# A change to a kernel

A Trainium2 kernel in Tile. Each change is traced through the code before it is run; then its result is given, and at the end why.

## The kernel

This version passes the check below.

~~~python
from contextlib import ExitStack
import concourse.bass as bass
import concourse.tile as tile
from concourse import mybir
from concourse.masks import make_block_diagonal, make_identity
from concourse._compat import with_exitstack
F32 = mybir.dt.float32
AF = mybir.ActivationFunctionType
ALU = mybir.AluOpType
AX = mybir.AxisListType
PSUM = bass.MemoryType.PSUM
HEADS = 8
EPS = 1e-5
UR = 4
BR = 12
PE_CHUNK = 3
PE_BANDS = (1, 3, 5, 6, 7)
DMA_TAPS = (1, 2)
@with_exitstack
def tile_restormer_block(
    ctx: ExitStack,
    tc: tile.TileContext,
    x: bass.AP,
    ln1_w: bass.AP,
    ln1_b: bass.AP,
    wq: bass.AP,
    wk: bass.AP,
    wv: bass.AP,
    wp: bass.AP,
    ln2_w: bass.AP,
    ln2_b: bass.AP,
    w_in: bass.AP,
    w_dw: bass.AP,
    w_out: bass.AP,
    out: bass.AP,
):
    nc = tc.nc
    B, C, H, W = x.shape
    P = 128
    HID = w_in.shape[0]
    NCH = HID // P
    NB, NU, UPB = H // BR, H // UR, BR // UR
    UT = UR * W
    TPU = UT // P
    NTOK = H * W
    HP, WP = H + 2, W + 2
    D = C // HEADS
    assert C == P and UT % P == 0 and H % BR == 0 and NCH == 4
    xv = x.rearrange("b c h w -> b c (h w)")
    ov = out.rearrange("b c h w -> b c (h w)")
    const = ctx.enter_context(tc.tile_pool(name="const", bufs=1))
    xpool = ctx.enter_context(tc.tile_pool(name="xpool", bufs=6))
    x1pool = ctx.enter_context(tc.tile_pool(name="x1pool", bufs=3))
    p_tr = ctx.enter_context(tc.tile_pool(name="p_tr", bufs=3, space=PSUM))
    p_h = ctx.enter_context(tc.tile_pool(name="p_h", bufs=2, space=PSUM))
    p_o = ctx.enter_context(tc.tile_pool(name="p_o", bufs=2, space=PSUM))
    p_g = ctx.enter_context(tc.tile_pool(name="p_g", bufs=1, space=PSUM))
    xbs, x1s = {}, {}
    def load_band(i, b):
        t = x1pool.tile([P, BR * W], F32, tag="x1", name=f"x1_{i}_{b}")
        nc.sync.dma_start(out=t, in_=xv[i, :, b * BR * W : (b + 1) * BR * W])
        x1s[i, b] = t
    def load_residual(i, b):
        t = xpool.tile([P, BR * W], F32, tag="xb", name=f"xb_{i}_{b}")
        nc.sync.dma_start(out=t, in_=xv[i, :, b * BR * W : (b + 1) * BR * W])
        xbs[i, b] = t
    ident = const.tile([P, P], F32, name="ident")
    make_identity(nc, ident)
    blocks = const.tile([P, P], F32, name="blocks")
    make_block_diagonal(nc, blocks, D)
    ones = const.tile([P, 1], F32, name="ones")
    nc.gpsimd.memset(ones, 1.0)
    mhalf = const.tile([P, 4], F32, name="mhalf")
    nc.gpsimd.memset(mhalf, -0.5)
    def column(v, name):
        t = const.tile([P, 1], F32, name=name)
        nc.scalar.dma_start(out=t, in_=v.rearrange("(c o) -> c o", o=1))
        return t
    w1, b1 = column(ln1_w, "w1"), column(ln1_b, "b1")
    w2, b2 = column(ln2_w, "w2"), column(ln2_b, "b2")
    wv_sb = const.tile([P, P], F32, name="wv_sb")
    nc.scalar.dma_start(out=wv_sb, in_=wv)
    dw = const.tile([P, NCH, 9], F32, name="dw")
    nc.scalar.dma_start(out=dw, in_=w_dw.rearrange("(n p) o kh kw -> p n (o kh kw)", p=P))
    wqkT = const.tile([P, 2 * P], F32, name="wqkT")
    cqk = const.tile([1, 2 * P], F32, name="cqk")
    wpT = const.tile([P, P], F32, name="wpT")
    winT = const.tile([P, NCH, P], F32, name="winT")
    woutT = const.tile([P, NCH, P], F32, name="woutT")
    comp = const.tile([P, 9, P], F32, name="comp")
    for b in range(2):
        load_band(0, b)
    with tc.tile_pool(name="setup", bufs=1) as sp, tc.tile_pool(name="setup2", bufs=2) as sp2:
        wqk_sb = sp.tile([P, 2, P], F32, name="wqk_sb")
        nc.scalar.dma_start(out=wqk_sb[:, 0, :], in_=wq)
        nc.scalar.dma_start(out=wqk_sb[:, 1, :], in_=wk)
        wp_sb = sp.tile([P, P], F32, name="wp_sb")
        nc.scalar.dma_start(out=wp_sb, in_=wp)
        win_sb = sp.tile([P, NCH, P], F32, name="win_sb")
        nc.scalar.dma_start(out=win_sb, in_=w_in.rearrange("(n p) c kh kw -> p n (c kh kw)", p=P))
        wout_sb = sp.tile([P, HID], F32, name="wout_sb")
        nc.scalar.dma_start(out=wout_sb, in_=w_out.rearrange("c j kh kw -> c (j kh kw)"))
        def transposed(dst, src):
            pt = p_tr.tile([P, P], F32, tag="tr", name="pt")
            nc.tensor.transpose(pt, src, ident)
            nc.vector.tensor_copy(dst, pt)
        wqkT0 = sp.tile([P, 2 * P], F32, name="wqkT0")
        for z in range(2):
            transposed(wqkT0[:, z * P : (z + 1) * P], wqk_sb[:, z, :])
        nc.vector.tensor_scalar(wqkT, wqkT0, w1, None, ALU.mult)
        pc = p_tr.tile([1, 2 * P], F32, tag="tr", name="pc")
        nc.tensor.matmul(pc, lhsT=b1, rhs=wqkT0, start=True, stop=True)
        nc.vector.tensor_copy(cqk, pc)
        transposed(wpT, wp_sb)
        for n in range(NCH):
            transposed(winT[:, n, :], win_sb[:, n, :])
            transposed(woutT[:, n, :], wout_sb[:, n * P : (n + 1) * P])
        for t in range(9):
            wt = sp2.tile([P, P], F32, tag="wt", name="wt")
            nc.vector.tensor_scalar(
                wt, win_sb[:, PE_CHUNK, :], dw[:, PE_CHUNK, t : t + 1], None, ALU.mult
            )
            transposed(comp[:, t, :], wt)
    pad = ctx.enter_context(tc.tile_pool(name="pad", bufs=1))
    xns = [pad.tile([P, HP, WP], F32, tag=f"xn{k}", name=f"xn{k}") for k in range(min(B, 2))]
    for xn in xns:
        nc.gpsimd.memset(xn[:, 0, :], 0.0)
        nc.gpsimd.memset(xn[:, HP - 1, :], 0.0)
        nc.gpsimd.memset(xn[:, 1 : HP - 1, 0:1], 0.0)
        nc.gpsimd.memset(xn[:, 1 : HP - 1, WP - 1 : WP], 0.0)
    small = ctx.enter_context(tc.tile_pool(name="small", bufs=4))
    xhp = ctx.enter_context(tc.tile_pool(name="xhp", bufs=3))
    att = ctx.enter_context(tc.tile_pool(name="att", bufs=1))
    keep = ctx.enter_context(tc.tile_pool(name="keep", bufs=2))
    h1p = ctx.enter_context(tc.tile_pool(name="h1p", bufs=3))
    prp = ctx.enter_context(tc.tile_pool(name="prp", bufs=3))
    h3p = ctx.enter_context(tc.tile_pool(name="h3p", bufs=2 * NCH))
    def interior(i, u):
        return xns[i % 2][:, 1 + u * UR : 1 + (u + 1) * UR, 1 : 1 + W]
    def rows(t):
        return t.rearrange("p (r w) -> p r w", w=W)
    def x_unit(i, u, of=xbs):
        b, s = divmod(u, UPB)
        return of[i, b][:, s * UT : (s + 1) * UT]
    def normalised(xt, name):
        pT = p_tr.tile([P, TPU, P], F32, tag="tr", name=f"pT_{name}")
        for j in range(TPU):
            nc.tensor.transpose(pT[:, j, :], xt[:, j * P : (j + 1) * P], ident)
        st = small.tile([P, TPU, 6], F32, tag="st", name=f"st_{name}")
        mv = small.tile([P, TPU, 2], F32, tag="mv", name=f"mv_{name}")
        for j in range(TPU):
            nc.vector.bn_stats(st[:, j, :], pT[:, j, :])
            nc.vector.bn_aggr(mv[:, j, :], st[:, j, :])
        ve = small.tile([P, TPU], F32, tag="ve", name=f"ve_{name}")
        nc.vector.tensor_scalar(ve, mv[:, :, 1], EPS, None, ALU.add)
        rstd = small.tile([P, TPU], F32, tag="rstd", name=f"rstd_{name}")
        nc.gpsimd.tensor_tensor(rstd, ve, mhalf[:, :TPU], ALU.pow)
        nb = small.tile([P, TPU], F32, tag="nb", name=f"nb_{name}")
        nc.vector.scalar_tensor_tensor(nb, mv[:, :, 0], -1.0, rstd, ALU.mult, ALU.mult)
        zT = xhp.tile([P, TPU, P], F32, tag="zT", name=f"zT_{name}")
        for j in range(TPU):
            nc.scalar.activation(
                zT[:, j, :], pT[:, j, :], AF.Identity,
                bias=nb[:, j : j + 1], scale=rstd[:, j : j + 1],
            )
        pB = p_tr.tile([P, UT], F32, tag="tr", name=f"pB_{name}")
        for j in range(TPU):
            nc.tensor.transpose(pB[:, j * P : (j + 1) * P], zT[:, j, :], ident)
        return zT, pB
    grams, sums, mats = {}, {}, {}
    def ln1_unit(i, u):
        if u == 0:
            grams[i] = p_g.tile([P, P], F32, tag="g", name=f"g_{i}")
            sums[i] = keep.tile([P, NU], F32, tag="sums", name=f"sums_{i}")
        zT, pB = normalised(x_unit(i, u, x1s), f"a{i}_{u}")
        for j in range(TPU):
            nc.tensor.matmul(
                grams[i], lhsT=zT[:, j, :], rhs=zT[:, j, :],
                start=(u == 0 and j == 0), stop=(u == NU - 1 and j == TPU - 1),
            )
        nc.scalar.activation(
            interior(i, u), rows(pB), AF.Identity, accum_out=sums[i][:, u : u + 1]
        )
    def attention(i):
        places = dict(gsb="ma", kq="ma", em="ma", y="ma", e="mb", a="mb", mT="mb")
        def sb(shape, tag, pool=att):
            return pool.tile(shape, F32, tag=places.get(tag, tag), name=f"{tag}_{i}")
        def ps(shape, tag):
            return p_tr.tile(shape, F32, tag="tr", name=f"{tag}_{i}")
        s = sb([P, 1], "s")
        nc.vector.tensor_reduce(s, sums[i], AX.X, ALU.add)
        g = sb([P, P], "gsb")
        nc.vector.tensor_copy(g, grams[i])
        ps_s = ps([1, P], "ps_s")
        nc.tensor.matmul(ps_s, lhsT=s, rhs=ident, start=True, stop=True)
        srow = sb([1, P], "srow")
        nc.vector.tensor_copy(srow, ps_s)
        ps_u = ps([P, 2 * P], "ps_u")
        nc.tensor.matmul(ps_u, lhsT=g, rhs=wqkT, start=True, stop=False)
        nc.tensor.matmul(ps_u, lhsT=srow, rhs=cqk, start=False, stop=True)
        u = sb([P, 2 * P], "u")
        nc.vector.tensor_copy(u, ps_u)
        ps_r = ps([1, 2 * P], "ps_r")
        nc.tensor.matmul(ps_r, lhsT=s, rhs=wqkT, start=True, stop=True)
        srqk = sb([1, 2 * P], "srqk")
        nc.vector.scalar_tensor_tensor(srqk, cqk, float(NTOK), ps_r, ALU.mult, ALU.add)
        prod = sb([P, 2 * P], "prod")
        nc.vector.tensor_mul(prod, u, wqkT)
        prow = sb([1, 2 * P], "prow")
        nc.vector.tensor_mul(prow, srqk, cqk)
        ps_n = ps([P, 2], "ps_n")
        for z in range(2):
            zs = slice(z * P, (z + 1) * P)
            nc.tensor.matmul(ps_n[:, z : z + 1], lhsT=prod[:, zs], rhs=ones, start=True, stop=False)
            nc.tensor.matmul(
                ps_n[:, z : z + 1], lhsT=prow[:, zs], rhs=ones[0:1, :], start=False, stop=True
            )
        n2 = sb([P, 2], "n2")
        nc.vector.tensor_scalar(n2, ps_n, 1e-24, None, ALU.max)
        rn = sb([P, 2], "rn")
        nc.gpsimd.tensor_tensor(rn, n2, mhalf[:, :2], ALU.pow)
        rq = sb([P, 1], "rq")
        nc.vector.tensor_scalar(rq, rn[:, 0:1], float(D) ** -0.5, None, ALU.mult)
        ps_kq = ps([P, P], "ps_kq")
        nc.tensor.matmul(ps_kq, lhsT=u[:, P:], rhs=wqkT[:, :P], start=True, stop=False)
        nc.tensor.matmul(ps_kq, lhsT=srqk[:, P:], rhs=cqk[:, :P], start=False, stop=True)
        kq = sb([P, P], "kq")
        nc.vector.tensor_scalar(kq, ps_kq, rn[:, 1:2], None, ALU.mult)
        ps_qk = ps([P, P], "ps_qk")
        nc.tensor.transpose(ps_qk, kq, ident)
        e = sb([P, P], "e")
        nc.scalar.activation(e, ps_qk, AF.Exp, scale=rq)
        em = sb([P, P], "em")
        nc.vector.tensor_mul(em, e, blocks)
        den = sb([P, 1], "den")
        nc.vector.tensor_reduce(den, em, AX.X, ALU.add)
        rden = sb([P, 1], "rden")
        nc.vector.reciprocal(rden, den)
        a = sb([P, P], "a")
        nc.vector.tensor_scalar(a, em, rden, None, ALU.mult)
        ps_y = ps([P, P], "ps_y")
        nc.tensor.matmul(ps_y, lhsT=a, rhs=wpT, start=True, stop=True)
        y = sb([P, P], "y")
        nc.vector.tensor_copy(y, ps_y)
        ps_m = ps([P, P], "ps_m")
        nc.tensor.matmul(ps_m, lhsT=wv_sb, rhs=y, start=True, stop=True)
        mT = sb([P, P], "mT")
        nc.vector.tensor_copy(mT, ps_m)
        mwT = sb([P, P], "mwT", keep)
        nc.vector.tensor_scalar(mwT, ps_m, w1, None, ALU.mult)
        ps_d = ps([P, 1], "ps_d")
        nc.tensor.matmul(ps_d, lhsT=mT, rhs=b1, start=True, stop=True)
        d = sb([P, 1], "d", keep)
        nc.vector.tensor_copy(d, ps_d)
        mats[i] = mwT, d
    def ln2_unit(i, u):
        mwT, d = mats[i]
        pm = p_h.tile([P, UT], F32, tag="h", name=f"pm_{i}_{u}")
        nc.tensor.matmul(rows(pm), lhsT=mwT, rhs=interior(i, u), start=True, stop=True)
        xt = x_unit(i, u)
        nc.vector.scalar_tensor_tensor(xt, pm, d, xt, ALU.add, ALU.add)
        _, pB = normalised(xt, f"b{i}_{u}")
        nc.scalar.activation(interior(i, u), rows(pB), AF.Identity, bias=b2, scale=w2)
    def composite(g):
        return g % NB in PE_BANDS
    def prepare(g, n, job):
        i, b = divmod(g, NB)
        xn, r0 = xns[i % 2], b * BR
        h1 = job["h1"] = h1p.tile([P, BR + 2, WP], F32, tag="h1", name=f"h1_{g}_{n}")
        for r in range(0, BR + 2, 5):
            k = min(5, BR + 2 - r)
            ph = p_h.tile([P, k, WP], F32, tag="h", name=f"ph_{g}_{n}_{r}")
            nc.tensor.matmul(
                ph, lhsT=winT[:, n, :], rhs=xn[:, r0 + r : r0 + r + k, :], start=True, stop=True
            )
            nc.scalar.copy(h1[:, r : r + k, :], ph)
        h3 = job["h3"] = h3p.tile([P, BR, W], F32, tag="h3", name=f"h3_{g}_{n}")
        h3s[g, n] = h3
        nc.scalar.activation(h3, h1[:, 0:BR, 0:W], AF.Copy, scale=dw[:, n, 0:1])
    def tap(n, job, t):
        dy, dx = divmod(t, 3)
        nc.vector.scalar_tensor_tensor(
            job["h3"], job["h1"][:, dy : dy + BR, dx : dx + W], dw[:, n, t : t + 1], job["h3"],
            ALU.mult, ALU.add,
        )
    def product(g, n, job, t):
        dy, dx = divmod(t, 3)
        pr = prp.tile([P, BR, W], F32, tag="pr", name=f"pr_{g}_{n}_{t}")
        nc.scalar.activation(
            pr, job["h1"][:, dy : dy + BR, dx : dx + W], AF.Copy, scale=dw[:, n, t : t + 1]
        )
        job.setdefault("pr", []).append(pr)
    def add_products(job):
        for pr in job["pr"][1:]:
            nc.gpsimd.dma_start(out=job["pr"][0], in_=pr, accum_op=ALU.add)
    def add_to_taps(job):
        nc.gpsimd.dma_start(out=job["h3"], in_=job["pr"][0], accum_op=ALU.add)
    def gelu(job):
        nc.scalar.activation(job["h3"], job["h3"], AF.Gelu)
    h3s = {}
    def by_matmuls(g, s):
        i, b = divmod(g, NB)
        xn = xns[i % 2]
        if s == 0:
            h3s[g, PE_CHUNK] = h3p.tile([P, BR, W], F32, tag="h3", name=f"h3_{g}_{PE_CHUNK}")
        h3 = h3s[g, PE_CHUNK]
        pc = p_h.tile([P, UR, W], F32, tag="h", name=f"pc_{g}_{s}")
        for t in range(9):
            dy, dx = divmod(t, 3)
            r = b * BR + s * UR + dy
            nc.tensor.matmul(
                pc, lhsT=comp[:, t, :], rhs=xn[:, r : r + UR, dx : dx + W],
                start=(t == 0), stop=(t == 8),
            )
        nc.scalar.activation(h3[:, s * UR : (s + 1) * UR, :], pc, AF.Gelu)
    def ffn_out(g, s):
        i, b = divmod(g, NB)
        po = p_o.tile([P, UT], F32, tag="o", name=f"po_{g}_{s}")
        for n in range(NCH):
            nc.tensor.matmul(
                rows(po), lhsT=woutT[:, n, :], rhs=h3s[g, n][:, s * UR : (s + 1) * UR, :],
                start=(n == 0), stop=(n == NCH - 1),
            )
        xt = x_unit(i, s + b * UPB)
        nc.vector.tensor_add(xt, po, xt)
        if s == UPB - 1:
            nc.sync.dma_start(out=ov[i, :, b * BR * W : (b + 1) * BR * W], in_=xbs[i, b])
    NG = B * NB
    jobs, first = [], []
    for g in range(NG):
        first.append(len(jobs))
        jobs += [(g, n) for n in range(NCH) if not (composite(g) and n == PE_CHUNK)]
    first += [len(jobs), len(jobs) + 3]
    for g in range(3):
        first.append(first[-1] + 3)
    places = []
    def at(when, work):
        places.append((when, len(places), work))
    def spread(start, end, works):
        for k, w in enumerate(works):
            at(start + (end - start) * k / len(works), w)
    taps_left = [t for t in range(1, 9) if t not in DMA_TAPS]
    for j, (g, n) in enumerate(jobs):
        job = {}
        at(j - 1, lambda g=g, n=n, job=job: prepare(g, n, job))
        for k, t in enumerate(taps_left):
            at(j + k / len(taps_left), lambda n=n, job=job, t=t: tap(n, job, t))
        for k, t in enumerate(DMA_TAPS):
            at(j + 0.4 * k, lambda g=g, n=n, job=job, t=t: product(g, n, job, t))
        at(j + 0.9, lambda job=job: add_products(job))
        at(j + 1.1, lambda job=job: add_to_taps(job))
        at(j + 1.9, lambda job=job: gelu(job))
    for g in range(NG):
        start, end = first[g], first[g + 1]
        if composite(g):
            spread(start, end, [lambda g=g, s=s: by_matmuls(g, s) for s in range(UPB)])
        spread(end + 1.2, end + 4.2, [lambda g=g, s=s: ffn_out(g, s) for s in range(UPB)])
        i, b = divmod(g, NB)
        if g >= 2:
            due = first[g - 1] - 1.7
            early = first[g - 2] - 1.7
            at(early - 3, lambda i=i, b=b: load_residual(i, b))
            units = range(b * UPB, (b + 1) * UPB)
            spread(early, due, [lambda i=i, u=u: ln2_unit(i, u) for u in units])
        if b == 0 and i + 1 < B:
            begin, done = first[g] - 0.5, first[g + 6] - 4.7
            for u in range(NU):
                when = begin + (done - begin) * u / NU
                if u % UPB == 0:
                    at(when - 2, lambda i=i, u=u: load_band(i + 1, u // UPB))
                at(when, lambda i=i, u=u: ln1_unit(i + 1, u))
            at(done, lambda i=i: attention(i + 1))
    for u in range(NU):
        if u % UPB == 0 and u // UPB + 2 < NB:
            load_band(0, u // UPB + 2)
        ln1_unit(0, u)
    attention(0)
    load_residual(0, 0)
    load_residual(0, 1)
    for u in range(2 * UPB):
        ln2_unit(0, u)
    for _, _, work in sorted(places, key=lambda p: p[:2]):
        work()
_INS = ['x', 'L0_conv_ln1_w', 'L0_conv_ln1_b', 'L0_conv_wq', 'L0_conv_wk', 'L0_conv_wv', 'L0_conv_wp',
        'L0_conv_ln2_w', 'L0_conv_ln2_b', 'L0_conv_w_in', 'L0_conv_w_dw', 'L0_conv_w_out']
def kernel(**inputs):
    import numpy as _np
    import concourse.bacc as _bacc
    import concourse.tile as _tile
    from concourse import mybir as _mybir
    from concourse.bass_utils import run_bass_kernel_spmd as _run
    nc = _bacc.Bacc("TRN2", target_bir_lowering=False, num_devices=1)
    arrays, args = {}, []
    for name in _INS:
        a = _np.ascontiguousarray(inputs[name])
        arrays[f"in_{name}_dram"] = a
        args.append(nc.dram_tensor(f"in_{name}_dram", a.shape, _mybir.dt.from_np(a.dtype), kind="ExternalInput").ap())
    args.append(nc.dram_tensor("out_0_dram", inputs["x"].shape, _mybir.dt.float32, kind="ExternalOutput").ap())
    with _tile.TileContext(nc) as tc:
        tile_restormer_block(tc, *args)
    r = _run(nc, [arrays], core_ids=[0])
    return r.results[0]["out_0_dram"]
~~~

## The check

Each version is built for the chip and then run in the instruction-level simulator with its race detector on. The run must end, and the outputs must be finite and agree with the reference within bounds. A version can fail by a data race, a semaphore race, a deadlock, NaN or inf, wrong values, a read of memory that it has not written, or a refusal by the build. The simulator fills memory that was never written with NaN and refuses most reads of bytes that still belong to an earlier tile. Tile gives a tile its slot at its first write; tiles of one tag take their slots in the order in which the code first writes them, while other ready work may be reordered; a deadlock over slots is found when the kernel is built. The race detector takes semaphore waits and drains, with what follows from them, as order. Queue order serves between TensorE's matmuls and transposes, except in the row-tile case below; on another engine it does not order a compute instruction's write after an earlier compute instruction's read, whatever the distance. It also counts as data races, when nothing orders them, two engines on one PSUM bank and 32-partition quadrant, reads included; two matmuls from different row tiles of one tiling mode into one bank and quadrant; and two Pool instructions in which different Q7 cores both read or both write the same 16 partitions, the cores being counted from each operand's start partition. A wait on an engine's compute instruction covers its earlier compute instructions. Most reads of SBUF or PSUM bytes last written under another tensor's name are refused, padding included.

## Change 1, to the kernel above

~~~diff
--- before.py
+++ after.py
@@ -16,6 +16,10 @@
 PE_CHUNK = 3
 PE_BANDS = (1, 3, 5, 6, 7)
 DMA_TAPS = (1, 2)
+BU = 2
+ATT = 2.2
+GAP = 0.8
+LEAD = 3.0
 @with_exitstack
 def tile_restormer_block(
     ctx: ExitStack,
@@ -52,8 +56,9 @@
     xpool = ctx.enter_context(tc.tile_pool(name="xpool", bufs=6))
     x1pool = ctx.enter_context(tc.tile_pool(name="x1pool", bufs=3))
     p_tr = ctx.enter_context(tc.tile_pool(name="p_tr", bufs=3, space=PSUM))
+    p_b = ctx.enter_context(tc.tile_pool(name="p_b", bufs=1, space=PSUM))
     p_h = ctx.enter_context(tc.tile_pool(name="p_h", bufs=2, space=PSUM))
-    p_o = ctx.enter_context(tc.tile_pool(name="p_o", bufs=2, space=PSUM))
+    p_o = ctx.enter_context(tc.tile_pool(name="p_o", bufs=1, space=PSUM))
     p_g = ctx.enter_context(tc.tile_pool(name="p_g", bufs=1, space=PSUM))
     xbs, x1s = {}, {}
     def load_band(i, b):
@@ -70,7 +75,7 @@
     make_block_diagonal(nc, blocks, D)
     ones = const.tile([P, 1], F32, name="ones")
     nc.gpsimd.memset(ones, 1.0)
-    mhalf = const.tile([P, 4], F32, name="mhalf")
+    mhalf = const.tile([P, BU * TPU], F32, name="mhalf")
     nc.gpsimd.memset(mhalf, -0.5)
     def column(v, name):
         t = const.tile([P, 1], F32, name=name)
@@ -88,8 +93,6 @@
     winT = const.tile([P, NCH, P], F32, name="winT")
     woutT = const.tile([P, NCH, P], F32, name="woutT")
     comp = const.tile([P, 9, P], F32, name="comp")
-    for b in range(2):
-        load_band(0, b)
     with tc.tile_pool(name="setup", bufs=1) as sp, tc.tile_pool(name="setup2", bufs=2) as sp2:
         wqk_sb = sp.tile([P, 2, P], F32, name="wqk_sb")
         nc.scalar.dma_start(out=wqk_sb[:, 0, :], in_=wq)
@@ -139,165 +142,241 @@
         return xns[i % 2][:, 1 + u * UR : 1 + (u + 1) * UR, 1 : 1 + W]
     def rows(t):
         return t.rearrange("p (r w) -> p r w", w=W)
-    def x_unit(i, u, of=xbs):
+    def x_unit(i, u, of):
         b, s = divmod(u, UPB)
         return of[i, b][:, s * UT : (s + 1) * UT]
-    def normalised(xt, name):
-        pT = p_tr.tile([P, TPU, P], F32, tag="tr", name=f"pT_{name}")
-        for j in range(TPU):
-            nc.tensor.transpose(pT[:, j, :], xt[:, j * P : (j + 1) * P], ident)
-        st = small.tile([P, TPU, 6], F32, tag="st", name=f"st_{name}")
-        mv = small.tile([P, TPU, 2], F32, tag="mv", name=f"mv_{name}")
-        for j in range(TPU):
-            nc.vector.bn_stats(st[:, j, :], pT[:, j, :])
-            nc.vector.bn_aggr(mv[:, j, :], st[:, j, :])
-        ve = small.tile([P, TPU], F32, tag="ve", name=f"ve_{name}")
-        nc.vector.tensor_scalar(ve, mv[:, :, 1], EPS, None, ALU.add)
-        rstd = small.tile([P, TPU], F32, tag="rstd", name=f"rstd_{name}")
-        nc.gpsimd.tensor_tensor(rstd, ve, mhalf[:, :TPU], ALU.pow)
-        nb = small.tile([P, TPU], F32, tag="nb", name=f"nb_{name}")
-        nc.vector.scalar_tensor_tensor(nb, mv[:, :, 0], -1.0, rstd, ALU.mult, ALU.mult)
-        zT = xhp.tile([P, TPU, P], F32, tag="zT", name=f"zT_{name}")
-        for j in range(TPU):
-            nc.scalar.activation(
-                zT[:, j, :], pT[:, j, :], AF.Identity,
-                bias=nb[:, j : j + 1], scale=rstd[:, j : j + 1],
-            )
-        pB = p_tr.tile([P, UT], F32, tag="tr", name=f"pB_{name}")
-        for j in range(TPU):
-            nc.tensor.transpose(pB[:, j * P : (j + 1) * P], zT[:, j, :], ident)
-        return zT, pB
     grams, sums, mats = {}, {}, {}
-    def ln1_unit(i, u):
-        if u == 0:
-            grams[i] = p_g.tile([P, P], F32, tag="g", name=f"g_{i}")
-            sums[i] = keep.tile([P, NU], F32, tag="sums", name=f"sums_{i}")
-        zT, pB = normalised(x_unit(i, u, x1s), f"a{i}_{u}")
-        for j in range(TPU):
-            nc.tensor.matmul(
-                grams[i], lhsT=zT[:, j, :], rhs=zT[:, j, :],
-                start=(u == 0 and j == 0), stop=(u == NU - 1 and j == TPU - 1),
-            )
-        nc.scalar.activation(
-            interior(i, u), rows(pB), AF.Identity, accum_out=sums[i][:, u : u + 1]
-        )
-    def attention(i):
-        places = dict(gsb="ma", kq="ma", em="ma", y="ma", e="mb", a="mb", mT="mb")
+    places = []
+    def at(when, work):
+        places.append((when, len(places), work))
+    def spread(start, end, works):
+        for k, w in enumerate(works):
+            at(start + (end - start) * k / len(works), w)
+    def norm_batch(s, i, k, second):
+        us = range(k * BU, (k + 1) * BU)
+        name = f"{'b' if second else 'a'}{i}_{k}"
+        of = xbs if second else x1s
+        d = {}
+        def begin():
+            d["st"] = small.tile([P, BU * TPU, 6], F32, tag="st", name=f"st_{name}")
+        def mix(u):
+            mwT, bias = mats[i]
+            pm = p_h.tile([P, UT], F32, tag="h", name=f"pm_{i}_{u}")
+            nc.tensor.matmul(rows(pm), lhsT=mwT, rhs=interior(i, u), start=True, stop=True)
+            d["pm", u] = pm, bias
+        def residual(u):
+            pm, bias = d.pop(("pm", u))
+            xt = x_unit(i, u, of)
+            nc.vector.scalar_tensor_tensor(xt, pm, bias, xt, ALU.add, ALU.add)
+        def forth(u):
+            pT = d["pT", u] = p_tr.tile([P, TPU, P], F32, tag="tr", name=f"pT_{name}_{u}")
+            xt = x_unit(i, u, of)
+            for j in range(TPU):
+                nc.tensor.transpose(pT[:, j, :], xt[:, j * P : (j + 1) * P], ident)
+        def stats(u):
+            for j in range(TPU):
+                nc.vector.bn_stats(d["st"][:, (u - us[0]) * TPU + j, :], d["pT", u][:, j, :])
+        def moments():
+            st, n = d["st"], BU * TPU
+            m2 = d["m2"] = small.tile([P, n], F32, tag="m2", name=f"m2_{name}")
+            dm = small.tile([P, n], F32, tag="dm", name=f"dm_{name}")
+            q = small.tile([P, n], F32, tag="q", name=f"q_{name}")
+            ve = d["ve"] = small.tile([P, n], F32, tag="ve", name=f"ve_{name}")
+            nc.vector.tensor_tensor(dm, st[:, :, 1], st[:, :, 4], ALU.subtract)
+            nc.vector.scalar_tensor_tensor(
+                q, st[:, :, 2], C * EPS, st[:, :, 5], ALU.add, ALU.add
+            )
+            nc.vector.tensor_tensor(m2, st[:, :, 1], st[:, :, 4], ALU.add)
+            nc.vector.scalar_tensor_tensor(dm, dm, 0.25, dm, ALU.mult, ALU.mult)
+            nc.vector.scalar_tensor_tensor(ve, q, 1.0 / C, dm, ALU.mult, ALU.add)
+        def power():
+            n = BU * TPU
+            rstd = d["rstd"] = small.tile([P, n], F32, tag="rstd", name=f"rstd_{name}")
+            nc.gpsimd.tensor_tensor(rstd, d["ve"], mhalf[:, :n], ALU.pow)
+        def shift():
+            n = BU * TPU
+            nb = d["nb"] = small.tile([P, n], F32, tag="nb", name=f"nb_{name}")
+            nc.vector.scalar_tensor_tensor(nb, d["m2"], -0.5, d["rstd"], ALU.mult, ALU.mult)
+        def scaled(u):
+            zT = d["zT", u] = xhp.tile([P, TPU, P], F32, tag="zT", name=f"zT_{name}_{u}")
+            pT = d.pop(("pT", u))
+            for j in range(TPU):
+                c = (u - us[0]) * TPU + j
+                nc.scalar.activation(
+                    zT[:, j, :], pT[:, j, :], AF.Identity,
+                    bias=d["nb"][:, c : c + 1], scale=d["rstd"][:, c : c + 1],
+                )
+        def back(u):
+            zT = d["zT", u]
+            pB = d["pB", u] = p_b.tile([P, UT], F32, tag="b", name=f"pB_{name}_{u}")
+            for j in range(TPU):
+                nc.tensor.transpose(pB[:, j * P : (j + 1) * P], zT[:, j, :], ident)
+        def gram(u):
+            if u == 0:
+                grams[i] = p_g.tile([P, 4 * P], F32, tag="g", name=f"g_{i}")
+            zT = d["zT", u]
+            for j in range(TPU):
+                nc.tensor.matmul(
+                    grams[i][:, :P], lhsT=zT[:, j, :], rhs=zT[:, j, :],
+                    start=(u == 0 and j == 0), stop=(u == NU - 1 and j == TPU - 1),
+                )
+        def place(u):
+            pB = d.pop(("pB", u))
+            if second:
+                nc.scalar.activation(interior(i, u), rows(pB), AF.Identity, bias=b2, scale=w2)
+            else:
+                if u == 0:
+                    sums[i] = keep.tile([P, NU], F32, tag="sums", name=f"sums_{i}")
+                nc.scalar.activation(
+                    interior(i, u), rows(pB), AF.Identity, accum_out=sums[i][:, u : u + 1]
+                )
+        at(s - 0.3, begin)
+        for m, u in enumerate(us):
+            t = s + 0.25 * m
+            if second:
+                at(t - 0.4, lambda u=u: mix(u))
+                at(t - 0.2, lambda u=u: residual(u))
+            at(t, lambda u=u: forth(u))
+            at(t + 0.15, lambda u=u: stats(u))
+        t = s + 0.25 * BU
+        at(t, moments)
+        at(t + 0.02, power)
+        at(t + 0.36, shift)
+        for m, u in enumerate(us):
+            at(t + 0.4 + 0.15 * m, lambda u=u: scaled(u))
+            at(t + 0.5 + 0.15 * m, lambda u=u: back(u))
+            at(t + 0.6 + 0.15 * m, lambda u=u: place(u))
+            if not second:
+                at(t + 0.55 + 0.15 * m, lambda u=u: gram(u))
+    def attention(s, i):
+        places_of = dict(gsb="ma", kq="ma", em="ma", y="ma", e="mb", a="mb", mT="mb")
+        steps = []
+        v = {}
         def sb(shape, tag, pool=att):
-            return pool.tile(shape, F32, tag=places.get(tag, tag), name=f"{tag}_{i}")
+            v[tag] = pool.tile(shape, F32, tag=places_of.get(tag, tag), name=f"{tag}_{i}")
+            return v[tag]
+        columns = dict(ps_s=128, ps_u=256, ps_r=0, ps_n=128, ps_kq=256, ps_qk=384, ps_y=0, ps_m=128, ps_d=256)
         def ps(shape, tag):
-            return p_tr.tile(shape, F32, tag="tr", name=f"{tag}_{i}")
-        s = sb([P, 1], "s")
-        nc.vector.tensor_reduce(s, sums[i], AX.X, ALU.add)
-        g = sb([P, P], "gsb")
-        nc.vector.tensor_copy(g, grams[i])
-        ps_s = ps([1, P], "ps_s")
-        nc.tensor.matmul(ps_s, lhsT=s, rhs=ident, start=True, stop=True)
-        srow = sb([1, P], "srow")
-        nc.vector.tensor_copy(srow, ps_s)
-        ps_u = ps([P, 2 * P], "ps_u")
-        nc.tensor.matmul(ps_u, lhsT=g, rhs=wqkT, start=True, stop=False)
-        nc.tensor.matmul(ps_u, lhsT=srow, rhs=cqk, start=False, stop=True)
-        u = sb([P, 2 * P], "u")
-        nc.vector.tensor_copy(u, ps_u)
-        ps_r = ps([1, 2 * P], "ps_r")
-        nc.tensor.matmul(ps_r, lhsT=s, rhs=wqkT, start=True, stop=True)
-        srqk = sb([1, 2 * P], "srqk")
-        nc.vector.scalar_tensor_tensor(srqk, cqk, float(NTOK), ps_r, ALU.mult, ALU.add)
-        prod = sb([P, 2 * P], "prod")
-        nc.vector.tensor_mul(prod, u, wqkT)
-        prow = sb([1, 2 * P], "prow")
-        nc.vector.tensor_mul(prow, srqk, cqk)
-        ps_n = ps([P, 2], "ps_n")
-        for z in range(2):
-            zs = slice(z * P, (z + 1) * P)
-            nc.tensor.matmul(ps_n[:, z : z + 1], lhsT=prod[:, zs], rhs=ones, start=True, stop=False)
-            nc.tensor.matmul(
-                ps_n[:, z : z + 1], lhsT=prow[:, zs], rhs=ones[0:1, :], start=False, stop=True
-            )
-        n2 = sb([P, 2], "n2")
-        nc.vector.tensor_scalar(n2, ps_n, 1e-24, None, ALU.max)
-        rn = sb([P, 2], "rn")
-        nc.gpsimd.tensor_tensor(rn, n2, mhalf[:, :2], ALU.pow)
-        rq = sb([P, 1], "rq")
-        nc.vector.tensor_scalar(rq, rn[:, 0:1], float(D) ** -0.5, None, ALU.mult)
-        ps_kq = ps([P, P], "ps_kq")
-        nc.tensor.matmul(ps_kq, lhsT=u[:, P:], rhs=wqkT[:, :P], start=True, stop=False)
-        nc.tensor.matmul(ps_kq, lhsT=srqk[:, P:], rhs=cqk[:, :P], start=False, stop=True)
-        kq = sb([P, P], "kq")
-        nc.vector.tensor_scalar(kq, ps_kq, rn[:, 1:2], None, ALU.mult)
-        ps_qk = ps([P, P], "ps_qk")
-        nc.tensor.transpose(ps_qk, kq, ident)
-        e = sb([P, P], "e")
-        nc.scalar.activation(e, ps_qk, AF.Exp, scale=rq)
-        em = sb([P, P], "em")
-        nc.vector.tensor_mul(em, e, blocks)
-        den = sb([P, 1], "den")
-        nc.vector.tensor_reduce(den, em, AX.X, ALU.add)
-        rden = sb([P, 1], "rden")
-        nc.vector.reciprocal(rden, den)
-        a = sb([P, P], "a")
-        nc.vector.tensor_scalar(a, em, rden, None, ALU.mult)
-        ps_y = ps([P, P], "ps_y")
-        nc.tensor.matmul(ps_y, lhsT=a, rhs=wpT, start=True, stop=True)
-        y = sb([P, P], "y")
-        nc.vector.tensor_copy(y, ps_y)
-        ps_m = ps([P, P], "ps_m")
-        nc.tensor.matmul(ps_m, lhsT=wv_sb, rhs=y, start=True, stop=True)
-        mT = sb([P, P], "mT")
-        nc.vector.tensor_copy(mT, ps_m)
-        mwT = sb([P, P], "mwT", keep)
-        nc.vector.tensor_scalar(mwT, ps_m, w1, None, ALU.mult)
-        ps_d = ps([P, 1], "ps_d")
-        nc.tensor.matmul(ps_d, lhsT=mT, rhs=b1, start=True, stop=True)
-        d = sb([P, 1], "d", keep)
-        nc.vector.tensor_copy(d, ps_d)
-        mats[i] = mwT, d
-    def ln2_unit(i, u):
-        mwT, d = mats[i]
-        pm = p_h.tile([P, UT], F32, tag="h", name=f"pm_{i}_{u}")
-        nc.tensor.matmul(rows(pm), lhsT=mwT, rhs=interior(i, u), start=True, stop=True)
-        xt = x_unit(i, u)
-        nc.vector.scalar_tensor_tensor(xt, pm, d, xt, ALU.add, ALU.add)
-        _, pB = normalised(xt, f"b{i}_{u}")
-        nc.scalar.activation(interior(i, u), rows(pB), AF.Identity, bias=b2, scale=w2)
+            c = columns[tag]
+            v[tag] = grams[i][: shape[0], c : c + shape[1]]
+            return v[tag]
+        def step(f):
+            steps.append(f)
+        @step
+        def _():
+            nc.vector.tensor_reduce(sb([P, 1], "s"), sums[i], AX.X, ALU.add)
+            nc.vector.tensor_copy(sb([P, P], "gsb"), grams[i][:, :P])
+            nc.tensor.matmul(ps([1, P], "ps_s"), lhsT=v["s"], rhs=ident, start=True, stop=True)
+        @step
+        def _():
+            nc.vector.tensor_copy(sb([1, P], "srow"), v["ps_s"])
+            nc.tensor.matmul(ps([P, 2 * P], "ps_u"), lhsT=v["gsb"], rhs=wqkT, start=True, stop=False)
+            nc.tensor.matmul(v["ps_u"], lhsT=v["srow"], rhs=cqk, start=False, stop=True)
+            nc.tensor.matmul(ps([1, 2 * P], "ps_r"), lhsT=v["s"], rhs=wqkT, start=True, stop=True)
+        @step
+        def _():
+            nc.vector.tensor_copy(sb([P, 2 * P], "u"), v["ps_u"])
+            nc.vector.scalar_tensor_tensor(
+                sb([1, 2 * P], "srqk"), cqk, float(NTOK), v["ps_r"], ALU.mult, ALU.add
+            )
+            nc.vector.tensor_mul(sb([P, 2 * P], "prod"), v["u"], wqkT)
+            nc.vector.tensor_mul(sb([1, 2 * P], "prow"), v["srqk"], cqk)
+            n = ps([P, 2], "ps_n")
+            for z in range(2):
+                zs = slice(z * P, (z + 1) * P)
+                nc.tensor.matmul(n[:, z : z + 1], lhsT=v["prod"][:, zs], rhs=ones, start=True, stop=False)
+                nc.tensor.matmul(
+                    n[:, z : z + 1], lhsT=v["prow"][:, zs], rhs=ones[0:1, :], start=False, stop=True
+                )
+            nc.tensor.matmul(ps([P, P], "ps_kq"), lhsT=v["u"][:, P:], rhs=wqkT[:, :P], start=True, stop=False)
+            nc.tensor.matmul(v["ps_kq"], lhsT=v["srqk"][:, P:], rhs=cqk[:, :P], start=False, stop=True)
+        @step
+        def _():
+            nc.vector.tensor_scalar(sb([P, 2], "n2"), v["ps_n"], 1e-24, None, ALU.max)
+            nc.gpsimd.tensor_tensor(sb([P, 2], "rn"), v["n2"], mhalf[:, :2], ALU.pow)
+        @step
+        def _():
+            pass
+        @step
+        def _():
+            nc.vector.tensor_scalar(sb([P, 1], "rq"), v["rn"][:, 0:1], float(D) ** -0.5, None, ALU.mult)
+            nc.vector.tensor_scalar(sb([P, P], "kq"), v["ps_kq"], v["rn"][:, 1:2], None, ALU.mult)
+            nc.tensor.transpose(ps([P, P], "ps_qk"), v["kq"], ident)
+            nc.scalar.activation(sb([P, P], "e"), v["ps_qk"], AF.Exp, scale=v["rq"])
+        @step
+        def _():
+            em = sb([P, P], "em")
+            nc.vector.tensor_mul(em, v["e"], blocks)
+            nc.vector.tensor_reduce(sb([P, 1], "den"), em, AX.X, ALU.add)
+            nc.vector.reciprocal(sb([P, 1], "rden"), v["den"])
+            nc.vector.tensor_scalar(sb([P, P], "a"), em, v["rden"], None, ALU.mult)
+            nc.tensor.matmul(ps([P, P], "ps_y"), lhsT=v["a"], rhs=wpT, start=True, stop=True)
+        @step
+        def _():
+            nc.vector.tensor_copy(sb([P, P], "y"), v["ps_y"])
+            nc.tensor.matmul(ps([P, P], "ps_m"), lhsT=wv_sb, rhs=v["y"], start=True, stop=True)
+        @step
+        def _():
+            nc.vector.tensor_scalar(sb([P, P], "mwT", keep), v["ps_m"], w1, None, ALU.mult)
+            nc.vector.tensor_copy(sb([P, P], "mT"), v["ps_m"])
+            nc.tensor.matmul(ps([P, 1], "ps_d"), lhsT=v["mT"], rhs=b1, start=True, stop=True)
+        @step
+        def _():
+            nc.vector.tensor_copy(sb([P, 1], "d", keep), v["ps_d"])
+            mats[i] = v["mwT"], v["d"]
+        for k, f in enumerate(steps):
+            at(s + k * ATT / len(steps), f)
     def composite(g):
         return g % NB in PE_BANDS
-    def prepare(g, n, job):
+    h3s = {}
+    def conv_job(j, g, n):
         i, b = divmod(g, NB)
         xn, r0 = xns[i % 2], b * BR
-        h1 = job["h1"] = h1p.tile([P, BR + 2, WP], F32, tag="h1", name=f"h1_{g}_{n}")
-        for r in range(0, BR + 2, 5):
+        d = {}
+        def hidden(r):
+            if r == 0:
+                d["h1"] = h1p.tile([P, BR + 2, WP], F32, tag="h1", name=f"h1_{g}_{n}")
             k = min(5, BR + 2 - r)
-            ph = p_h.tile([P, k, WP], F32, tag="h", name=f"ph_{g}_{n}_{r}")
+            ph = d["ph", r] = p_h.tile([P, k, WP], F32, tag="h", name=f"ph_{g}_{n}_{r}")
             nc.tensor.matmul(
                 ph, lhsT=winT[:, n, :], rhs=xn[:, r0 + r : r0 + r + k, :], start=True, stop=True
             )
-            nc.scalar.copy(h1[:, r : r + k, :], ph)
-        h3 = job["h3"] = h3p.tile([P, BR, W], F32, tag="h3", name=f"h3_{g}_{n}")
-        h3s[g, n] = h3
-        nc.scalar.activation(h3, h1[:, 0:BR, 0:W], AF.Copy, scale=dw[:, n, 0:1])
-    def tap(n, job, t):
-        dy, dx = divmod(t, 3)
-        nc.vector.scalar_tensor_tensor(
-            job["h3"], job["h1"][:, dy : dy + BR, dx : dx + W], dw[:, n, t : t + 1], job["h3"],
-            ALU.mult, ALU.add,
-        )
-    def product(g, n, job, t):
-        dy, dx = divmod(t, 3)
-        pr = prp.tile([P, BR, W], F32, tag="pr", name=f"pr_{g}_{n}_{t}")
-        nc.scalar.activation(
-            pr, job["h1"][:, dy : dy + BR, dx : dx + W], AF.Copy, scale=dw[:, n, t : t + 1]
-        )
-        job.setdefault("pr", []).append(pr)
-    def add_products(job):
-        for pr in job["pr"][1:]:
-            nc.gpsimd.dma_start(out=job["pr"][0], in_=pr, accum_op=ALU.add)
-    def add_to_taps(job):
-        nc.gpsimd.dma_start(out=job["h3"], in_=job["pr"][0], accum_op=ALU.add)
-    def gelu(job):
-        nc.scalar.activation(job["h3"], job["h3"], AF.Gelu)
-    h3s = {}
+        def kept(r):
+            ph = d.pop(("ph", r))
+            nc.scalar.copy(d["h1"][:, r : r + min(5, BR + 2 - r), :], ph)
+        def window(t):
+            dy, dx = divmod(t, 3)
+            return d["h1"][:, dy : dy + BR, dx : dx + W]
+        def first_tap():
+            h3 = h3s[g, n] = h3p.tile([P, BR, W], F32, tag="h3", name=f"h3_{g}_{n}")
+            nc.scalar.activation(h3, window(0), AF.Copy, scale=dw[:, n, 0:1])
+        def product(t):
+            pr = d["pr", t] = prp.tile([P, BR, W], F32, tag="pr", name=f"pr_{g}_{n}_{t}")
+            nc.scalar.activation(pr, window(t), AF.Copy, scale=dw[:, n, t : t + 1])
+        def tap(t):
+            h3 = h3s[g, n]
+            nc.vector.scalar_tensor_tensor(
+                h3, window(t), dw[:, n, t : t + 1], h3, ALU.mult, ALU.add
+            )
+        def sum_products():
+            for t in DMA_TAPS[1:]:
+                nc.gpsimd.dma_start(out=d["pr", DMA_TAPS[0]], in_=d["pr", t], accum_op=ALU.add)
+        def add_products():
+            nc.gpsimd.dma_start(out=h3s[g, n], in_=d["pr", DMA_TAPS[0]], accum_op=ALU.add)
+        def gelu():
+            nc.scalar.activation(h3s[g, n], h3s[g, n], AF.Gelu)
+        for k, r in enumerate(range(0, BR + 2, 5)):
+            at(j - 1.1 + 0.15 * k, lambda r=r: hidden(r))
+            at(j - 1.0 + 0.15 * k, lambda r=r: kept(r))
+        at(j - 0.5, first_tap)
+        for k, t in enumerate(DMA_TAPS):
+            at(j - 0.2 + 0.3 * k, lambda t=t: product(t))
+        left = [t for t in range(1, 9) if t not in DMA_TAPS]
+        for k, t in enumerate(left):
+            at(j + k / len(left), lambda t=t: tap(t))
+        at(j + 0.4, sum_products)
+        at(j + 1.15, add_products)
+        at(j + 1.95, gelu)
     def by_matmuls(g, s):
         i, b = divmod(g, NB)
         xn = xns[i % 2]
@@ -321,8 +400,11 @@
                 rows(po), lhsT=woutT[:, n, :], rhs=h3s[g, n][:, s * UR : (s + 1) * UR, :],
                 start=(n == 0), stop=(n == NCH - 1),
             )
-        xt = x_unit(i, s + b * UPB)
-        nc.vector.tensor_add(xt, po, xt)
+        h3s["po", g, s] = po
+    def add_out(g, s):
+        i, b = divmod(g, NB)
+        xt = x_unit(i, s + b * UPB, xbs)
+        nc.vector.tensor_add(xt, h3s.pop(("po", g, s)), xt)
         if s == UPB - 1:
             nc.sync.dma_start(out=ov[i, :, b * BR * W : (b + 1) * BR * W], in_=xbs[i, b])
     NG = B * NB
@@ -330,57 +412,43 @@
     for g in range(NG):
         first.append(len(jobs))
         jobs += [(g, n) for n in range(NCH) if not (composite(g) and n == PE_CHUNK)]
-    first += [len(jobs), len(jobs) + 3]
-    for g in range(3):
-        first.append(first[-1] + 3)
-    places = []
-    def at(when, work):
-        places.append((when, len(places), work))
-    def spread(start, end, works):
-        for k, w in enumerate(works):
-            at(start + (end - start) * k / len(works), w)
-    taps_left = [t for t in range(1, 9) if t not in DMA_TAPS]
+    first += [len(jobs) + 3 * k for k in range(3)]
+    def job_of(g):
+        if g < 0:
+            return 3.4 * g
+        lo = int(g)
+        return first[lo] + (g - lo) * (first[lo + 1] - first[lo])
     for j, (g, n) in enumerate(jobs):
-        job = {}
-        at(j - 1, lambda g=g, n=n, job=job: prepare(g, n, job))
-        for k, t in enumerate(taps_left):
-            at(j + k / len(taps_left), lambda n=n, job=job, t=t: tap(n, job, t))
-        for k, t in enumerate(DMA_TAPS):
-            at(j + 0.4 * k, lambda g=g, n=n, job=job, t=t: product(g, n, job, t))
-        at(j + 0.9, lambda job=job: add_products(job))
-        at(j + 1.1, lambda job=job: add_to_taps(job))
-        at(j + 1.9, lambda job=job: gelu(job))
+        conv_job(j, g, n)
     for g in range(NG):
         start, end = first[g], first[g + 1]
         if composite(g):
-            spread(start, end, [lambda g=g, s=s: by_matmuls(g, s) for s in range(UPB)])
-        spread(end + 1.2, end + 4.2, [lambda g=g, s=s: ffn_out(g, s) for s in range(UPB)])
-        i, b = divmod(g, NB)
-        if g >= 2:
-            due = first[g - 1] - 1.7
-            early = first[g - 2] - 1.7
-            at(early - 3, lambda i=i, b=b: load_residual(i, b))
-            units = range(b * UPB, (b + 1) * UPB)
-            spread(early, due, [lambda i=i, u=u: ln2_unit(i, u) for u in units])
-        if b == 0 and i + 1 < B:
-            begin, done = first[g] - 0.5, first[g + 6] - 4.7
-            for u in range(NU):
-                when = begin + (done - begin) * u / NU
-                if u % UPB == 0:
-                    at(when - 2, lambda i=i, u=u: load_band(i + 1, u // UPB))
-                at(when, lambda i=i, u=u: ln1_unit(i + 1, u))
-            at(done, lambda i=i: attention(i + 1))
-    for u in range(NU):
-        if u % UPB == 0 and u // UPB + 2 < NB:
-            load_band(0, u // UPB + 2)
-        ln1_unit(0, u)
-    attention(0)
-    load_residual(0, 0)
-    load_residual(0, 1)
-    for u in range(2 * UPB):
-        ln2_unit(0, u)
-    for _, _, work in sorted(places, key=lambda p: p[:2]):
-        work()
+            spread(start + 0.5, end + 0.5, [lambda g=g, s=s: by_matmuls(g, s) for s in range(UPB)])
+        for s in range(UPB):
+            at(end + 1.3 + 0.8 * s, lambda g=g, s=s: ffn_out(g, s))
+            at(end + 1.7 + 0.8 * s, lambda g=g, s=s: add_out(g, s))
+    batches = []
+    for i in range(B):
+        begin2 = job_of(NB * i - 1) - LEAD
+        due1 = begin2 - ATT - 1.6
+        begin1 = job_of(NB * (i - 1)) - 1.0 if i else due1 - GAP * NU // BU
+        for k in range(NU // BU):
+            batches.append((begin1 + (due1 - begin1) * k / (NU // BU), i, k, False))
+            batches.append((job_of(NB * i + (BU * k - UPB) / UPB) - LEAD, i, k, True))
+    batches.sort(reverse=True)
+    last = 1e9
+    for s, i, k, second in batches:
+        last = s = min(s, last - GAP)
+        norm_batch(s, i, k, second)
+        if not second and k == NU // BU - 1:
+            attention(s + 1.5, i)
+        for u in range(k * BU, (k + 1) * BU):
+            if u % UPB == 0:
+                load = load_residual if second else load_band
+                at(s - 2, lambda load=load, i=i, b=u // UPB: load(i, b))
+    with tc.manual_schedule():
+        for _, _, work in sorted(places, key=lambda p: p[:2]):
+            work()
 _INS = ['x', 'L0_conv_ln1_w', 'L0_conv_ln1_b', 'L0_conv_wq', 'L0_conv_wk', 'L0_conv_wv', 'L0_conv_wp',
         'L0_conv_ln2_w', 'L0_conv_ln2_b', 'L0_conv_w_in', 'L0_conv_w_dw', 'L0_conv_w_out']
 def kernel(**inputs):
~~~

### Trace

1. The diff, hunk by hunk.
   - Constants `BU`, `ATT`, `GAP`, `LEAD` are added.
   - PSUM: `p_b` (1) is new and `p_o` goes from 2 to 1. `mhalf` becomes `[P, BU*TPU]`. The early `load_band` calls go.
   - `normalised`, `ln1_unit` and `ln2_unit` become `norm_batch`, with pieces placed by time and new small tags `m2`, `dm`, `q`. The gram tile grows to `[P, 4*P]`.
   - `attention` becomes timed steps whose PSUM results are columns of `grams[i]`.
   - `prepare` and its helpers become `conv_job`. `add_out` is split from `ffn_out`.
   - Batches are placed backwards with `GAP`, and everything runs under `tc.manual_schedule()`.

2. Shapes. `ph` holds 5 rows of W+2 in one bank, `UT % P == 0`, and `PE_BANDS` reaches 7 with BR=12. These fit H=W=96: TPU=3, NU=24, NB=8, 12 batches per phase. B is not printed; two images are traced. Banks: 3+1+2+1+1 = 8, which fits. `mhalf` has 6 columns, and both `[:, :n]` with n=6 and `[:, :2]` fit.

3. Does `moments` compute the variance? `ve = (st2 + C*EPS + st5)/C + 0.25*(st1-st4)^2`, and `nb = -0.5*(st1+st4)*rstd`. This is exact for two halves of 64 if fields 2 and 5 are sums of squared deviations. The Trainium skill does not give that layout, so a small doubt stays. `stats` runs at s+0.15 and s+0.40, `moments` at s+0.5, so all six columns are written first.

4. Can the shared gram bank lose a sum? `ps_r` takes columns 0..255 after `gsb` and `srow` have been copied out. `ps_kq` takes 256..383 after `u` has been copied. Each open group (`ps_u`, each `ps_n` column, `ps_kq`) gets its closing matmul before another start in that bank. The Trainium skill's PSUM page says a first matmul clears bits and not data, so `ps_n` stays readable after `ps_kq` starts. One tile holds everything, so Tile serialises the engines on that bank.

5. Job times. Composite bands have 3 jobs and the others 4: `first` = 0, 4, 7, 11, 14, 18, 21, 24, 27, ... For image 1, `begin1` = -1 and `due1` = 24-3-2.2-1.6 = 17.2, so the first-phase step is 18.2/12 = 1.5167. After the `min(s, last - GAP)` pass the batches around job 13 are 15.683, 14.883, 14.083, 12.65, 11.85, 11.05. Batch k=9 is at -1+9*1.5167 = 12.65 and is not moved, since 14.083-0.8 = 13.283 is later.

6. Batch pools. `pT` lives from s to s+0.9, and from s+0.25 to s+1.05. With spacing at least 0.8, the next batch's second `pT` at s+1.05 needs the slot freed at s+0.9, so three slots suffice. `pB`: 1.0 to 1.1, then 1.15 to 1.25, one at a time. `po`: end+1.3 to 1.7, 2.1 to 2.5, 2.9 to 3.3, one at a time. `x1`: band 3 loads at s4-2, at least s1+0.4, after band 0's last transpose at s1. `xb`: the load six bands later is over two job units after the output DMA.

7. `pr`: job j's tiles start at j-0.2 and j+0.1 and end at j+1.15 and j+0.4. Job j+1's second starts at j+1.1. Three are then live: job j's first and both of job j+1. The allocator takes from a free pool, so the slot of job j's second serves.

8. Image order. Attention 0 starts at -10.95+1.5 = -9.45, after the last place at -9.7, and sets `mats[0]` at -7.47; the first `mix` is at -6.8. `gram` of image 1 first writes at 0.05, later. For convolution, unit 3b+3 is placed no later than `first[b]`-1.9, before `hidden` at `first[b]`-1.1.

9. `h3`: do 8 slots (`bufs=2 * NCH`) serve? A group's four tiles are last read by `ffn_out(g, 2)` at `first[g+1]`+1.3+1.6 = `first[g+1]`+2.9. The first tile of group g+2 is first written by `first_tap` at `first[g+2]`-0.5. If group g+1 is composite, that is `first[g+1]`+2.5, which is 0.4 earlier in the written order.
   - g=2, g+1=3: `first[3]` = 11. Group 2's four tiles are held until 13.9.
   - Group 3's four were started at 10.5, 11.5, 12.5 (`first_tap` of jobs 11, 12, 13) and 11.5 (`by_matmuls`). Group 1's were released at 7+2.9 = 9.9.
   - At 13.5 eight tiles are live and job 14's `first_tap` needs a ninth.

10. Could PE still run ahead to `ffn_out(2, 2)` and free the slots, with ScalarE standing at `first_tap`?
   - ScalarE written order: `first_tap` (job 14) at 13.5, then batch 12.65's `scaled` at 13.55 and 13.70.
   - PE written order: that batch's `back` at 13.65 and 13.80, `ffn_out(2, 2)` at 13.9.
   - `back` reads `zT`, which `scaled` writes. So `first_tap` waits on `ffn_out(2, 2)`, which stands behind `back` on PE, which waits on `scaled`, which stands behind `first_tap` on ScalarE.
   - This is a closed cycle if each engine keeps the written order. No spare slot breaks it.

11. Did the version before have the same overlap? There `prepare` wrote `h3` at `first[g+2]`-1 while `ffn_out` ran to end+3.2, so the slots were short too. Its scheduler could put other ready work ahead of the stalled activation. `with tc.manual_schedule():` now wraps every placed item. Its body is not printed; its name and the finely placed times indicate that the written order is kept. An earlier overlap, at 6.5 against 6.9 for groups 0 and 2, fails already if one global order is kept.

12. Other places. `p_h`: `pm`, `ph` and `pc` overlap at most tightly, and at 6.5 `pc` is held behind the same stalled `first_tap`. Pool's `pow` covers all 128 partitions with aligned operands, so its cores do not cross. `att` tags `ma` and `mb` are each read out before the next tile of the tag.

13. Weighing. The slot cycle on `h3` depends on order alone and comes before any question of values; a slot deadlock is found at build. The remaining doubts are the meaning of `manual_schedule` and the statistics layout. The forecast is a deadlock over `h3` slots between `first_tap` and `ffn_out`.

Verdict before the run: it deadlocks (chance of passing: 17 in 100).

### Result

The version deadlocked.

~~~text
DeadlockException: Deadlock detected!
Tile h3_2_0_1752 (needed by I-1753, InstActivation from kernel.py::352) is waiting for a slot of tag 'h3' of pool 'h3p' (bufs=8); all of that tag's slots are held by h3_0_0_1135, h3_0_1_1207, h3_0_2_1294, h3_0_3_1381, h3_1_0_1464, h3_1_1_1541, h3_1_2_1650, h3_1_3_1543.
Tile ph_2_1_0_1785 (needed by I-1786, InstMatmult from kernel.py::341) is waiting for a slot of tag 'h' of pool 'p_h' (bufs=2); all of that tag's slots are held by pc_1_2_1755, pm_0_12_1782.
If the tiles on a line above must be live at the same time, raise bufs= for their tag or give some of them another tag.
  line 467, in kernel: with _tile.TileContext(nc) as tc:
~~~

## Trying a fix

Steps 9 to 11 found this fault: `h3_2_0` needs a slot at 6.5, while groups 0 and 1 hold all eight until `ffn_out(0, 2)` at 6.9. The `ph_2_1_0` line follows from it, since `pc_1_2` is read behind that `first_tap`. The release can be written earlier.

~~~diff
--- before.py
+++ after.py
@@ -426,6 +426,6 @@
             spread(start + 0.5, end + 0.5, [lambda g=g, s=s: by_matmuls(g, s) for s in range(UPB)])
         for s in range(UPB):
-            at(end + 1.3 + 0.8 * s, lambda g=g, s=s: ffn_out(g, s))
-            at(end + 1.7 + 0.8 * s, lambda g=g, s=s: add_out(g, s))
+            at(end + 1.1 + 0.6 * s, lambda g=g, s=s: ffn_out(g, s))
+            at(end + 1.5 + 0.6 * s, lambda g=g, s=s: add_out(g, s))
     batches = []
     for i in range(B):
~~~

The last `ffn_out` moves to `end` + 2.3, before the earliest `first_tap` two groups on at `end` + 2.5, and the first stays after the last `gelu` at `end` + 0.95. `po` lives 1.1 to 1.5, 1.7 to 2.1 and 2.3 to 2.7, so one slot serves. `pc` falls outside the `ph` windows, so `p_h` needs two. No space is added. Doubts left are the statistics layout and values never yet checked. Chance of passing: 83 in 100.

The patched version passed the check.

The pass confirms that writing the last `ffn_out` before `first_tap` of two groups on removes the cycle with eight slots; the patched version was not run on a chip. It cures the fault for the check and undoes nothing of the change. It gives up slack: the first `ffn_out` stands 0.15 after the last `gelu` instead of 0.35. The margin before `first_tap` is 0.2. No hunk was tested alone.

## Why change 1 failed

The deciding rule, that a first write waits for a free slot of its tag, is in the message. Under a kept order, the read that frees the slot must not stand behind that write on any chain of engine queues, data and waits for other slots.

The first kernel had eight slots and an overlap too, 6.0 against 7.2. It had no `manual_schedule`, so other ready work could likely go first.

On a chip. The build stops while the instructions are being ordered, so no program exists and nothing reaches a chip.

The trace in hindsight. Step 9 decided it, by setting the first write against the last read for eight slots. Step 10 closed the cycle on groups 2 and 4. The build stopped earlier, on groups 0 and 2, which step 11 named with the right 6.5 and 6.9. There the link on PE is the message's second line and not `back`: the `ph_2_1_0` matmul, also placed at 6.9, stands before `ffn_out(0, 2)` and waits for a slot of `p_h`, and the read of `pc_1_2`, which holds one, stands behind `first_tap` on ScalarE.

Step 11 guessed the unprinted body of `manual_schedule`. The message fits a kept order.

The doubt in step 3 about the `bn_stats` fields is settled as far as the check's bounds go: the patched version keeps `moments` unchanged. The `p_h` tightness of step 12 needed no change either.

To carry over. When a kernel is moved under a fixed written order, compare for each tag the time of the first write that needs one slot more than `bufs` with the earliest last read among the tiles that then hold the slots, and follow each engine's queue between the two.
